# A change to a kernel

A Trainium2 kernel in raw Bass. Each change is traced through the code before it is run; then its result is given, and at the end why.

## The inputs

From the reference program:

~~~python
kernel_name = 'mk_macaron_d1_jaxref_r8_c379bd'
_drawn_inputs = setup_inputs
def setup_inputs(seed: int=0):
    np.random.seed(seed)
    _w = jnp.asarray
    def _L0_attn_setup():
        import jax, jax.numpy as jnp
        import numpy as np
        import math
        DIM = 128
        NUM_HEADS = 16
        HEAD_DIM = DIM // NUM_HEADS
        MAX_BIAS = 8.0
        SCALE = HEAD_DIM ** (-0.5)
        def _alibi_slopes(n):
            def pow2(n):
                start = 2.0 ** (-2.0 ** (-(math.log2(n) - 3)))
                return [start * start ** i for i in range(n)]
            if math.log2(n).is_integer():
                return pow2(n)
            c = 2 ** math.floor(math.log2(n))
            return pow2(c) + _alibi_slopes(2 * c)[0::2][:n - c]
        def _rotate_half(t):
            t1, t2 = jnp.split(t, 2, axis=-1)
            return jnp.concatenate([-t2, t1], axis=-1)
        key = jax.random.key(seed)
        k1, k2, k3, k4 = jax.random.split(key, 4)
        B, N, C = (2, 256, DIM)
        x = jax.random.normal(k1, (B, N, C), dtype=jnp.float32)
        qkv_w = jax.random.normal(k2, (3 * C, C), dtype=jnp.float32) * C ** (-0.5)
        proj_w = jax.random.normal(k3, (C, C), dtype=jnp.float32) * C ** (-0.5)
        proj_b = jax.random.normal(k4, (C,), dtype=jnp.float32) * 0.01
        slopes = jnp.asarray(np.array(_alibi_slopes(NUM_HEADS), dtype=np.float32))
        return {'x': x, 'qkv_w': qkv_w, 'proj_w': proj_w, 'proj_b': proj_b, 'slopes': slopes}
    _L0_attn_in = _L0_attn_setup()
    def _L0_ffn_setup():
        import jax, jax.numpy as jnp
        import numpy as np
        D = 128
        F = 352
        E = 8
        TOP_K = 2
        key = jax.random.key(seed)
        ks = jax.random.split(key, 6)
        std = 0.02
        x = jax.random.normal(ks[0], (2, 256, D), dtype=jnp.float32)
        router_w = jax.random.normal(ks[1], (D, E), dtype=jnp.float32) * std
        w1 = jax.random.normal(ks[2], (E, D, F), dtype=jnp.float32) * std
        v1 = jax.random.normal(ks[3], (E, D, F), dtype=jnp.float32) * std
        w2 = jax.random.normal(ks[4], (E, F, D), dtype=jnp.float32) * std
        bias = jnp.zeros((D,), dtype=jnp.float32)
        return {'x': x, 'router_w': router_w, 'w1': w1, 'v1': v1, 'w2': w2, 'bias': bias}
    _L0_ffn_in = _L0_ffn_setup()
    _d = {'L0_attn_x': _L0_attn_in['x'], 'L0_attn_qkv_w': _L0_attn_in['qkv_w'], 'L0_attn_proj_w': _L0_attn_in['proj_w'], 'L0_attn_proj_b': _L0_attn_in['proj_b'], 'L0_attn_slopes': _L0_attn_in['slopes'], 'L0_ffn_router_w': _L0_ffn_in['router_w'], 'L0_ffn_w1': _L0_ffn_in['w1'], 'L0_ffn_v1': _L0_ffn_in['v1'], 'L0_ffn_w2': _L0_ffn_in['w2'], 'L0_ffn_bias': _L0_ffn_in['bias']}
    _x0 = _d['L0_attn_x']
    _d['L0_attn_x'] = jax.random.normal(jax.random.fold_in(jax.random.key(seed), 1), (8, 256, 128), dtype=_x0.dtype)
    del _x0
    return _d
def setup_inputs(seed=0):
    import zlib
    import numpy as np
    out = dict(_drawn_inputs(seed))
    spreads = {'L0_ffn_bias': (0.0, 0.1)}
    factors = {'L0_attn_proj_b': 5.756,
     'L0_ffn_router_w': 8.0,
     'L0_ffn_w1': 8.0,
     'L0_ffn_v1': 8.0,
     'L0_ffn_w2': 8.0}
    for name, (base, spread) in spreads.items():
        noise = np.random.default_rng([zlib.crc32(name.encode()), seed]).standard_normal(out[name].shape)
        drawn = base * np.exp(spread * noise) if base else spread * noise
        out[name] = jnp.asarray(drawn.astype(out[name].dtype))
    for name, factor in factors.items():
        out[name] = (out[name] * factor).astype(out[name].dtype)
    return out
~~~

## The kernel

This version passes the check below. Parts that the changes do not touch are left out, as marked.

~~~python
from contextlib import ExitStack
import concourse.bass as bass
from concourse import mybir
F32 = mybir.dt.float32
F32R = mybir.dt.float32r
BF16 = mybir.dt.bfloat16
U32 = mybir.dt.uint32
I32 = mybir.dt.int32
ALU = mybir.AluOpType
ACT = mybir.ActivationFunctionType
AX = mybir.AxisListType
B, N, D = 8, 256, 128
P = 128
TB = N // P
NT = B * TB
H, HD = 16, 8
E, F = 8, 352
EPS = 1e-5
REG = B * N + 2 * P
NB = (2 * B * N + E * (P - 1)) // P
GS = 3
NG = NB // GS
SPARE = NB - 2 * B * N // P
BLOCK_ROWS = E * REG // P + SPARE
# ... lines 25 to 34 stand in the diff
CHUNKS = [(4, 4), (2, 8)]
S1_SLOTS = [2, 2, 2, 2, 2, 2, 1, 1, 1, 1, 0, 0, 0, 0, 0, 0]
S1_FIRST = [sum(S1_SLOTS[:s]) for s in range(16)]
def macaron(nc, x, small_w, w1, v1, w2, ffn_bias, proj_b, slopes, ident, dist, dist_t, rope, expert_ids,
            far, ones_rows, out):
    ctx = ExitStack()
    with ctx:
        ctx.enter_context(nc.allow_low_precision(reason="exact splits"))
        def sb(name, shape, dt=F32):
            return ctx.enter_context(nc.sbuf_tensor(name, shape, dt))
        def sem(name):
            return ctx.enter_context(nc.semaphore(name))
        def sems(name, n):
            return [ctx.enter_context(nc.semaphore(f"{name}{i}")) for i in range(n)]
        xres = sb("xres", [P, NT, D])
# ... lines 50 to 52 left out
        stage = sb("stage", [P, RING * TB * 4 * N])
        stage_up = stage[:, 0:E * 2 * F].rearrange("p (e f) -> p e f", e=E)
        dist_sb, dist_t_sb = stage[:, E * 2 * F:E * 2 * F + P], stage[:, E * 2 * F + P:E * 2 * F + 2 * P]
        far_v = stage[0:H, 0:2 * N].rearrange("p (s n) -> p s n", s=2)
# ... lines 57 to 64 stand in the diff
        idn, idn_r = sb("idn", [P, P]), sb("idn_r", [P, P], F32R)
        xbT_hi = [sb(f"xbT_hi{i}", [P, GS * P], F32R) for i in range(2)]
# ... lines 67 to 90 stand in the diff
        slope_col = sb("slope_col", [H, 1])
        ids = sb("ids", [P, TB, E])
        bst = sb("bst", [P, NT, 6])
        mv = sb("mv", [P, NT, 2])
        rstd = sb("rstd", [P, NT])
        nmr = sb("nmr", [P, NT])
        mhalf = sb("mhalf", [P, 4])
        top = sb("top", [P, NT, 8])
        ix = sb("ix", [P, 4, 8], U32)
# ... lines 100 to 108 stand in the diff
        pos = sb("pos", [P, 2, NT], U32)
        wts = [sb(f"wts{r}", [P, NT, 2]) for r in range(2)]
        ex = sb("ex", [P, NT, 8])
        sm, rs = sb("sm", [P, NT]), sb("rs", [P, NT])
        nm = sb("nm", [P, TB, H])
        rden = sb("rden", [P, 2, 4 * TB * 2, 1])
        own, own_lo = sb("own", [P, E]), sb("own_lo", [P, E])
        zoff = sb("zoff", [P, 1])
        zscrap = sb("zscrap", [P, 1])
# ... lines 118 to 137 stand in the diff
        psS1, psS2, psO, psD, psA = bank[0:2], bank[2:5], bank[5], bank[6], bank[7]
        xin = sems("xin", 4)
        idn_landed, trig_landed, small_landed, const_landed = (sem(n) for n in (
            "idn_landed", "trig_landed", "small_landed", "const_landed"))
# ... lines 142 to 148 stand in the diff
        LNS = ("f1", "at", "f2")
        stats_done = [sem(f"stats_done_{w}") for w in LNS]
        mean_done = [sem(f"mean_done_{w}") for w in LNS]
        rstd_done = [sem(f"rstd_done_{w}") for w in LNS]
        eps_done = [sem(f"eps_done_{w}") for w in LNS]
        nmr_done = [sem(f"nmr_done_{w}") for w in LNS]
        xn_done = [sem(f"xn_done_{w}") for w in LNS]
        xT_full = [sem(f"xT_full_{w}") for w in LNS]
# ... lines 157 to 166 stand in the diff
        comb = sems("comb", 2)
        v_full_at, v_copied, qk_full, cos_done, sin_done = (sem(n) for n in (
            "v_full_at", "v_copied", "qk_full", "cos_done", "sin_done"))
        split_step = sem("split_step")
# ... lines 171 to 189 left out
        def _(sp):
# ... lines 191 to 195 left out
            sp.dma_start(dist_t_sb, dist_t).then_inc(trig_landed, 16)
            sp.dma_start(ids[:, :, :], expert_ids).then_inc(ids_landed, 16)
            for e in range(E):
                sp.dma_start(stage_up[:, e, 0:F], w1[e]).then_inc(up_landed[e], 16)
# ... lines 200 to 209 stand in the diff
            sp.dma_start(hbias[:, :], ffn_bias.partition_broadcast(P)).then_inc(const_landed, 16)
            sp.dma_start(pbias[:, :], proj_b.partition_broadcast(P)).then_inc(const_landed, 16)
            sp.dma_start(rope_sb[:, :, :], rope).then_inc(const_landed, 16)
            def blocks(r):
# ... lines 214 to 218 left out
                else:
                    for i in range(2):
                        sp.wait_ge(scat2[i], 16 * 2 * NT // 2)
                rows = []
                for g in range(2):
                    rows += loaded(mybir.EngineType.SP, tab_r, g, BLOCK_ROWS - 1)
# ... lines 225 to 233 stand in the diff
                    if n % GS == 0 and n + XB < first + NB:
# ... lines 235 to 255 stand in the diff
                for i in range(RING):
                    sp.dma_start(ks[i][QK_ROWS:QK_ROWS + 3, :, :], d_far[:, 0]).then_inc(rows_landed, 16)
# ... lines 258 to 266 stand in the diff
                    for s, dst in ((0, q), (1, k)):
                        for t, pair in enumerate(PAIRS):
                            if pair[s] == level:
                                sp.dma_start(dst[t * HD:(t + 1) * HD, :, :], lev[:, level, s, :]
                                             ).then_inc(stack_landed[b % RING], 16)
            def max_rows(b):
# ... lines 273 to 276 left out
                sp.dma_start(q[S1_ROWS + 1:S2_ROWS, :, :], ml[:, 1, :]).then_inc(mrow_landed, 16)
            blocks(0)
            stack(0)
# ... lines 280 to 285 stand in the diff
                    max_rows(b + 1)
            blocks(1)
            for b in range(B):
                sp.wait_ge(comb[1], (b + 1) * 4)
# ... lines 290 to 292 left out
        def _(pool):
            def rstd_of(w, c, first_tile, tiles):
# ... lines 295 to 300 left out
                pool.wait_ge(rstd_done[w], c + 1)
                nc.gpsimd.tensor_tensor(nmr[:, t], nmr[:, t], rstd[:, t], ALU.mult).then_inc(nmr_done[w], 1)
# ... lines 303 to 326 stand in the diff
                nc.gpsimd.tensor_tensor(rc, rc, rsn, ALU.add).then_inc(split_step, 1)
                pool.wait_ge(split_step, b * 5 + 2)
# ... lines 329 to 364 stand in the diff
            nc.gpsimd.tensor_tensor(own[:, :], above, below, ALU.mult).then_inc(zmem, 1)
            pool.wait_ge(zmem, 5)
            nc.gpsimd.tensor_tensor(own_lo[:, :], own[:, :], raw, ALU.mult).then_inc(zmem, 1)
            nc.gpsimd.memset(ones[:, :], 1.0).then_inc(pool_const, 1)
# ... lines 369 to 379 left out
            nc.gpsimd.iota(tri8[:, :, :], [[1, E], [-1, E]], base=0, channel_multiplier=0,
                           allow_small_or_imprecise_dtypes=True).then_inc(pool_const, 1)
            nc.gpsimd.memset(mhalf[:, :], -0.5).then_inc(pool_const, 1)
            pool.wait_ge(pool_const, 12)
# ... lines 384 to 423 stand in the diff
            rstd_of(1, 2, 4, TB)
# ... lines 425 to 450 stand in the diff
            act.dma_start(wsm[:, :], small_w).then_inc(small_landed, 16)
            def ln_apply(w, c, first_tile, tiles, dst):
                act.wait_ge(nmr_done[w], c + 1)
                for t in range(first_tile, first_tile + tiles):
                    nc.scalar.activation(dst(t), xres[:, t, :], ident_f, bias=nmr[:, t:t + 1],
                                         scale=rstd[:, t:t + 1]).then_inc(xn_done[w], 1)
# ... lines 457 to 475 left out
            def blocks(r):
                first, last = r * NB, r * NB + NB
                xbT_high(first // GS)
                for n in range(first, last + 2):
                    if n < last:
# ... lines 481 to 483 left out
                        nc.scalar.activation(gel[:, n % 2, :], up_a[n % 2][:, 0:F], gelu).then_inc(gelu_done, 1)
                    if n % GS == 1 and n + 2 < last:
# ... lines 486 to 497 stand in the diff
                act.wait_ge(split_step, b * 5 + 2 * level + 1)
                if level == 0 and b:
                    act.wait_ge(stack_landed[(b - 1) % RING], ((b - 1) // RING + 1) * 16 * 2 * len(PAIRS))
# ... lines 501 to 520 left out
            def aT_copy(b):
                act.wait_ge(aT_full, b + 1)
# ... lines 523 to 529 stand in the diff
                    xT_copy(0, c - 1, xT1[(c - 1) % 2], bank[6 + (c - 1) % 2][:, :])
            up_high(0)
            act.wait_ge(idn_landed, 16)
            nc.scalar.activation(idn_r[:, :], idn[:, :], copy).then_inc(idn_r_done, 1)
# ... lines 534 to 550 left out
            for b in range(B + 1):
                for s in range(16):
# ... lines 553 to 566 left out
                    if s == 7 and b + 2 < B:
                        part(b + 2, 1)
# ... lines 569 to 575 stand in the diff
                        max_high(b + 1)
                    if s == 12 and b >= 1:
                        xT_copy(2, b - 1, xT, psA[:, 0:N])
# ... lines 579 to 584 left out
        def _(dve):
# ... lines 586 to 607 left out
            def route_pos(r, c, rank):
                T = CHUNKS[r][0]
                dve.wait_ge(rank_full[r], c + 1)
                nc.vector.tensor_tensor(base[:, 0:T, :], rank[:, 0:T, :], run[r][:, c % 2, None, :].broadcast_to([P, T, E]),
                                        ALU.add).then_inc(rt[r], 1)
                nc.vector.tensor_tensor(run[r][:, (c + 1) % 2, :], rank[:, T, :], run[r][:, c % 2, :], ALU.add).then_inc(rt[r], 1)
                dve.wait_ge(rt[r], rt_at(r, c, 2 * T + 4))
                nc.vector.tensor_tensor(sel[:, :, 0:T, :], oh[:, :, c * T:(c + 1) * T, :], base[:, None, 0:T, :].broadcast_to([P, 2, T, E]),
# ... lines 616 to 621 stand in the diff
                nc.vector.tensor_tensor(tgt, end[:, :, None].broadcast_to([P, E, 16]), thr[:, :, :], ALU.is_gt
                                        ).then_inc(tab[r], 1)
                dve.wait_ge(tab[r], 1)
                nc.vector.tensor_reduce(nb, tgt, AX.X, ALU.add).then_inc(tab[r], 1)
# ... lines 626 to 638 left out
                nc.vector.tensor_reduce(trow, tlm, AX.X, ALU.add).then_inc(tab[r], 1)
                dve.wait_ge(tab[r], 8)
                nc.vector.tensor_tensor(tab_r[:, :, 0:GS], trow.rearrange("p (g k) -> p g k", k=GS),
# ... lines 642 to 661 stand in the diff
                dve.wait_ge(zstep[r], 1)
                nc.vector.tensor_reduce(zrow[:, :], own_lo[:, :], AX.X, ALU.add).then_inc(zstep[r], 1)
                dve.wait_ge(zstep[r], 2)
# ... lines 665 to 701 left out
            def blocks(r):
                first, last = r * NB, r * NB + NB
# ... lines 704 to 720 left out
            def near_low(i, h):
                dve.wait_ge(near_hi_done, i * H + h + 1)
                nc.vector.scalar_tensor_tensor(near_lo[i][:, h, :], dist_t_sb if i else dist_sb, slope8[:, h:h + 1],
                                               near_hi[i][:, h, :].bitcast(F32), ALU.mult, ALU.subtract).then_inc(near_done, 1)
            def combine(r, b):
# ... lines 726 to 737 stand in the diff
                if b:
                    dve.wait_ge(split_step, b * 5)
                nc.vector.tensor_tensor(rc, psA[:, :].rearrange("p (s n) -> p s n", s=2),
                                        rope_sb[:, 0:1, :].broadcast_to([P, 2, N]), ALU.mult).then_inc(cos_done, 1)
                for half in range(2):
                    src, dst = slice(half * 64, half * 64 + 64), slice(64 - half * 64, 128 - half * 64)
# ... lines 744 to 779 left out
            dve.wait_ge(pool_const, 13)
            dve.wait_ge(zmem, 6)
            nc.vector.tensor_reduce(zoff[:, :], own_lo[:, :], AX.X, ALU.add).then_inc(zoff_done, 1)
# ... lines 783 to 794 stand in the diff
            blocks(0)
            def combined_stats(b):
                dve.wait_ge(comb[0], 4 * b + 4)
# ... lines 798 to 810 left out
            for b in range(B + 1):
                for s in range(16):
# ... lines 813 to 832 left out
                        route_top(1, b - 1, lg)
                    if s == 15 and b >= 1:
# ... lines 835 to 841 stand in the diff
                combine(1, b)
        @block.tensor
        def _(pe):
# ... lines 845 to 860 left out
            def blocks(r):
                experts = []
                first, last = r * NB, r * NB + NB
                def xbT(g):
                    experts.extend(loaded(mybir.EngineType.PE, tab_e, g - r * NG, E - 1))
                    for n in range(GS * g, GS * g + GS):
                        pe.wait_ge(xb_landed[n % XB], 16 * (n // XB + 1))
# ... lines 868 to 874 stand in the diff
                def up(n, dst, a, done):
                    s = slice((n % GS) * P, (n % GS + 1) * P)
                    hi, lo = xbT_hi[(n // GS) % 2][:, s], xbT_lo[(n // GS) % 2][:, s]
# ... lines 878 to 915 left out
            def ln_T(w, b, src):
                pe.wait_ge(xn_done[w], 2 * b + 2)
                for t in range(TB):
                    i = nc.tensor.transpose(psA[:, t * P:(t + 1) * P], src(t), idn[:, :])
                i.then_inc(xT_full[w], 1)
# ... lines 921 to 1003 left out
            for c in range(6):
                if c < 4:
                    if c >= 2:
# ... lines 1007 to 1013 stand in the diff
                if 1 <= c < 5:
                    logits(0, c - 1, xT1[(c - 1) % 2], bank[c - 1][:, 0:32])
# ... lines 1016 to 1027 left out
            for b in range(B + 1):
                for s in range(16):
# ... lines 1030 to 1055 left out
                        out_T(b, 0)
                    if s == 11 and b >= 1:
                        if b + 2 < B:
# ... lines 1059 to 1065 stand in the diff
                        ranks(1, b - 1, rank)
            blocks(1)
def _constants():
    import numpy as np
    ident = np.eye(P, dtype=np.float32)
    pos = np.arange(N)
# ... lines 1072 to 1082 left out
    rows = np.stack([pos >= P] * 3 + [pos < P] * 3 + [pos >= 0] * 2).astype(np.dtype("bfloat16"))
    rows = np.broadcast_to(rows[:, None, :], (8, H, N))
    return [np.ascontiguousarray(a) for a in (ident, dist, dist.T, rope, ids, far, rows)]
def kernel(L0_attn_x, L0_attn_qkv_w, L0_attn_proj_w, L0_attn_proj_b, L0_attn_slopes, L0_ffn_router_w, L0_ffn_w1,
# ... lines 1087 to 1094 left out
    ident, dist, dist_t, rope, ids, far, rows = _constants()
# ... lines 1096 to 1106 left out
~~~

## The check

Each version is built for the chip and then run in the instruction-level simulator with its race detector on. The run must end, and the outputs must be finite and agree with the reference within bounds. A version can fail by a data race, a semaphore race, a deadlock, NaN or inf, wrong values, a read of memory that it has not written, or a refusal by the build. The simulator fills memory that was never written with NaN and refuses most reads of bytes that still belong to an earlier tile.

## Change 1, to the kernel above

~~~diff
--- before.py
+++ after.py
@@ -25,10 +25,14 @@
 ZG = 8
 FCH = [(0, 128), (128, 128), (256, 96)]
 XB, YS = 6, 3
+XW = D + 1
+ZR = ZG + 1 + SPARE
+SCRAP = 2 * B * N
+YP_ROWS = SCRAP + P * ZR
 PAIRS = [(0, 0), (1, 0), (2, 0), (0, 1), (1, 1), (0, 2)]
 QK_ROWS = len(PAIRS) * HD
-S1_ROWS = 66
-S2_ROWS = 68
+S1_ROWS = QK_ROWS + 6
+S2_ROWS = S1_ROWS + 2
 VW = 32
 RING = 3
 CQ, CK, CV, CP, CR, CEND = 0, 128, 256, 384, 512, 520
@@ -57,8 +61,11 @@
         probs = stage[:, :].rearrange("p (g k h n) -> p g k h n", g=RING, k=TB, h=4)
         near_hi = [sb(f"near_hi{i}", [P, H, P], F32R) for i in range(2)]
         near_lo = [sb(f"near_lo{i}", [P, H, P], F32R) for i in range(2)]
-        qs = [sb(f"qs{i}", [P, H, N], BF16) for i in range(RING)]
-        ks = [sb(f"ks{i}", [P, H, N], BF16) for i in range(RING)]
+        qk_rows = sb("qk_rows", [P, 2 * RING, H, N], BF16)
+        qs, ks = [qk_rows[:, i] for i in range(RING)], [qk_rows[:, RING + i] for i in range(RING)]
+        qk_f = qk_rows[:, :, :, :].rearrange("p a h n -> p (a h n)").bitcast(F32)
+        xn1 = qk_f[:, 0:NT * 2 * XW].rearrange("p (t k w) -> p t k w", t=NT, k=2)
+        zero_rows1 = qk_f[:, 4608:4608 + ZR * XW].rearrange("p (z w) -> p z w", w=XW)
         ml = qs[0][96:96 + H, 0:2, :]
         vaug = sb("vaug", [P, RING, TB, H, HD + 1])
         rope_sb = sb("rope_sb", [P, 2, N])
@@ -67,24 +74,27 @@
         xbT_lo = [sb(f"xbT_lo{i}", [P, GS * P], F32R) for i in range(2)]
         lev = sb("lev", [P, 3, 2, N], BF16)
         far_l = lev[0:H]
-        xn2 = sb("xn2", [P, 2, TB, D])
-        scr = sb("scr", [P, 3328])
+        xn2 = sb("xn2", [P, 2, TB, XW])
+        scr = sb("scr", [P, 3336])
         def cut(a, n):
             return scr[:, a:a + n]
-        xn1 = cut(0, NT * D).rearrange("p (t d) -> p t d", t=NT)
         xT1 = [cut(2304 + 512 * i, 512) for i in range(2)]
-        xb = cut(0, XB * P).rearrange("p (s d) -> p s d", s=XB)
-        gel = cut(768, 2 * F).rearrange("p (s f) -> p s f", s=2)
-        hid = cut(1472, 2 * F).rearrange("p (s f) -> p s f", s=2)
-        hTs = cut(2176, 2 * 384).rearrange("p (s f) -> p s f", s=2)
-        ysb = cut(2944, YS * P).rearrange("p (s d) -> p s d", s=YS)
+        xb = cut(0, XB * XW).rearrange("p (s d) -> p s d", s=XB)
+        gel = cut(776, 2 * F).rearrange("p (s f) -> p s f", s=2)
+        hid = cut(1480, 2 * F).rearrange("p (s f) -> p s f", s=2)
+        hTs = cut(2184, 2 * 384).rearrange("p (s f) -> p s f", s=2)
+        ysb = cut(2952, YS * P).rearrange("p (s d) -> p s d", s=YS)
         rc = cut(0, 2 * N).rearrange("p (s n) -> p s n", s=2)
         rsn = cut(512, 2 * N).rearrange("p (s n) -> p s n", s=2)
         oT = cut(1024, 512)
         xT = cut(1536, N)
         att = cut(1792, N).rearrange("p (t d) -> p t d", t=TB)
         xnat = cut(2048, N).rearrange("p (t d) -> p t d", t=TB)
-        grow = cut(2304, 4 * 2 * D).rearrange("p (s k d) -> p s k d", s=4, k=2)
+        grow = cut(2304, 2 * TB * D).rearrange("p (k t d) -> p k t d", k=2, t=TB)
+        xn2_again = cut(2816, 2 * TB * XW).rearrange("p (s t w) -> p s t w", s=2, t=TB)
+        early = stage[:, 2 * N:2 * N + 3 * 2 * TB * D].rearrange("p (b k t d) -> p b k t d", b=3, k=2, t=TB)
+        late = stage[:, 0:NT * 2 * D].rearrange("p (b k t d) -> p b k t d", b=B, k=2, t=TB)
+        dest = sb("dest", [P, 2 * NB], U32)
         hbias, pbias = sb("hbias", [P, D]), sb("pbias", [P, D])
         tri, ones = sb("tri", [P, P], BF16), sb("ones", [P, P], BF16)
         slope8 = sb("slope8", [P, H])
@@ -100,9 +110,6 @@
         ixf = sb("ixf", [P, 4, 2])
         oh = sb("oh", [P, 2, NT, E], BF16)
         sel = sb("sel", [P, 2, 4, E])
-        shift = sb("shift", [P, 2, E])
-        posy = sb("posy", [P, 2, NT], U32)
-        yoff = sb("yoff", [P, 2, NT])
         ohb = [sb(f"ohb{r}", [P, CHUNKS[r][0] + 1, E], BF16) for r in range(2)]
         base = sb("base", [P, 4, E])
         run = [sb(f"run{r}", [P, 2, E]) for r in range(2)]
@@ -118,20 +125,18 @@
         zrow, zat, zend, zaway = sb("zrow", [P, 1]), sb("zat", [P, 1]), sb("zend", [P, 1]), sb("zaway", [P, 1])
         zgroup = sb("zgroup", [P, 1], U32)
         zpos = sb("zpos", [P, 2, 1], U32)
-        zeros = [qs[1][:, :, :].rearrange("p h n -> p (h n)").bitcast(F32), qs[2][:, :, :].rearrange("p h n -> p (h n)").bitcast(F32)]
+        zero_rows2 = qk_f[:, 4096:4096 + (ZG + 1) * XW].rearrange("p (z w) -> p z w", w=XW)
         thr, tri8 = sb("thr", [P, E, 16]), sb("tri8", [P, E, E])
         ig = sb("ig", [1, NB])
-        moved = [xn2[:, :, :, :].rearrange("p a t d -> p (a t d)")[:, 0:2 * NT * E].rearrange("p (k t e) -> p k t e", k=2, t=NT),
-                 cut(1472, 2 * NT * E).rearrange("p (k t e) -> p k t e", k=2, t=NT)]
-        tgt = scr[:, 2304:2432].rearrange("p (e j) -> p e j", e=E)
-        tsel = scr[:, 2432:2496].rearrange("p (e j) -> p e j", e=E)
-        nb, m16, ends = scr[:, 2496:2504], scr[0:1, 2504:2512], scr[:, 2512:2520]
-        tle = scr[0:1, 2520:2832].rearrange("p (n e) -> p n e", e=E)
-        tlm = scr[0:1, 2832:3144].rearrange("p (n e) -> p n e", e=E)
-        trow = scr[0:1, 3144:3144 + NB]
+        tgt = scr[:, 0:128].rearrange("p (e j) -> p e j", e=E)
+        tsel = scr[:, 128:192].rearrange("p (e j) -> p e j", e=E)
+        nb, m16, ends = scr[:, 192:200], scr[0:1, 200:208], scr[:, 208:216]
+        tle = scr[0:1, 216:528].rearrange("p (n e) -> p n e", e=E)
+        tlm = scr[0:1, 528:840].rearrange("p (n e) -> p n e", e=E)
+        trow = scr[0:1, 840:840 + NB]
         tab_e, tab_r = sb("tab_e", [1, NG, 4], I32), sb("tab_r", [1, NG, 4], I32)
-        xs = [nc.dram_tensor(f"xs{r}", (BLOCK_ROWS * P + P, D), F32, kind="Internal").ap() for r in range(2)]
-        ys = [nc.dram_tensor(f"ys{r}", (NB * P, D), F32, kind="Internal").ap() for r in range(2)]
+        xs = [nc.dram_tensor(f"xs{r}", (BLOCK_ROWS * P + P, XW), F32, kind="Internal").ap() for r in range(2)]
+        yp = [nc.dram_tensor(f"yp{r}", (YP_ROWS, D), F32, kind="Internal").ap() for r in range(2)]
         d_far = nc.dram_tensor("d_far", (3, 2, H, N), BF16, kind="Internal").ap()
         bank = [ctx.enter_context(nc.psum_tensor(f"bank{i}", [P, 512], F32)) for i in range(8)]
         up_a, up_v, psH, psX = bank[0:2], bank[2:4], bank[4:7], bank[7]
@@ -142,7 +147,7 @@
         up_landed = sems("up_landed", E)
         down_landed, far_landed, ids_landed = sem("down_landed"), sem("far_landed"), sem("ids_landed")
         wu_hi_done, wu_lo_done, idn_r_done = sem("wu_hi_done"), sem("wu_lo_done"), sem("idn_r_done")
-        tri_done, pool_const, zero_done, pv_clean = sem("tri_done"), sem("pool_const"), sem("zero_done"), sem("pv_clean")
+        tri_done, pool_const, vaug_done, pv_clean = sem("tri_done"), sem("pool_const"), sem("vaug_done"), sem("pv_clean")
         slope_done, near_hi_done, near_done, far_step = (sem(n) for n in (
             "slope_done", "near_hi_done", "near_done", "far_step"))
         far_out, rows_landed, bias_added, half_done = sem("far_out"), sem("rows_landed"), sem("bias_added"), sem("half_done")
@@ -157,10 +162,12 @@
         xT_done = [sem(f"xT_done_{w}") for w in LNS]
         lg_full, rt, rank_full, pos_done = sems("lg_full", 2), sems("rt", 2), sems("rank_full", 2), sems("pos_done", 2)
         zstep, zero_landed, zfill, zmem = sems("zstep", 2), sems("zero_landed", 2), sem("zfill"), sem("zmem")
-        zoff_done, spare_landed, ypos_done = sem("zoff_done"), sem("spare_landed"), sem("ypos_done")
+        zoff_done, spare_landed = sem("zoff_done"), sem("spare_landed")
+        numbered, again_done, numbers_at = sem("numbered"), sems("again_done", 2), sem("numbers_at")
         gate_step, gate_exp, tab = sems("gate_step", 2), sems("gate_exp", 2), sems("tab", 2)
         scat1, scat2 = sem("scat1"), sems("scat2", 2)
-        xb_landed, y_stored, g_landed = sems("xb_landed", XB), sems("y_stored", YS), sems("g_landed", 4)
+        xb_landed, y_stored, dest_done = sems("xb_landed", XB), sems("y_stored", YS), sem("dest_done")
+        early_landed, g_landed, late_landed = sems("early_landed", 3), sem("g_landed"), sems("late_landed", B)
         xbT_full, xbT_hi_done, xbT_lo_done, a_full, v_full, gelu_done, hid_done = (sem(n) for n in (
             "xbT_full", "xbT_hi_done", "xbT_lo_done", "a_full", "v_full", "gelu_done", "hid_done"))
         hT_full, hTs_done, y_full, y_copied = (sem(n) for n in ("hT_full", "hTs_done", "y_full", "y_copied"))
@@ -200,10 +207,10 @@
                 sp.dma_start(stage_up[:, e, F:2 * F], v1[e]).then_inc(up_landed[e], 16)
             for k, (f, w) in enumerate(FCH):
                 sp.dma_start(wd[0:w, :, k, :], w2[:, f:f + w, :].rearrange("e p d -> p e d")).then_inc(down_landed, 16)
-            sp.wait_ge(zmem, 1)
+            sp.wait_ge(numbered, 3)
             for r in range(2):
                 sp.dma_start(xs[r][E * REG:E * REG + SPARE * P, :].rearrange("(k p) d -> p k d", p=P),
-                             zeros[0][:, 0:SPARE * P].rearrange("p (k d) -> p k d", k=SPARE)).then_inc(spare_landed, 16)
+                             zero_rows1[:, ZG + 1:ZR, :]).then_inc(spare_landed, 16)
             sp.dma_start(dist_sb, dist).then_inc(const_landed, 16)
             sp.dma_start(slope8[:, :], slopes.partition_broadcast(P)).then_inc(const_landed, 16)
             sp.dma_start(slope_col[:, :], slopes.rearrange("(h o) -> h o", o=1)).then_inc(const_landed, 16)
@@ -225,9 +232,6 @@
                 first = r * NB
                 def load(n):
                     sp.dma_start(xb[:, n % XB, :], xs[r][bass.ds(rows[n - first] * P, P), :]).then_inc(xb_landed[n % XB], 16)
-                def store(n):
-                    sp.wait_ge(y_copied, n + 1)
-                    sp.dma_start(ys[r][(n - first) * P:(n - first + 1) * P, :], ysb[:, n % YS, :]).then_inc(y_stored[n % YS], 16)
                 for n in range(first, first + XB):
                     load(n)
                 for n in range(first, first + NB):
@@ -235,21 +239,29 @@
                         rows += loaded(mybir.EngineType.SP, tab_r, (n + XB - first) // GS, BLOCK_ROWS - 1)
                     if n + XB < first + NB:
                         sp.wait_ge(xbT_full, n // GS + 1)
+                        sp.wait_ge(dest_done, n // GS + 1)
                         load(n + XB)
-                    if n == 33:
+                    if n == 6:
+                        far_in()
+                    if n == 30:
                         far_rows()
-                    if n >= first + 3:
-                        store(n - 3)
-                for n in range(first + NB - 3, first + NB):
-                    store(n)
-            def far_rows():
+                for s in range(YS):
+                    sp.wait_ge(y_stored[s], 16 * NB // YS * (r + 1))
+                for b in range(3 if r == 0 else B):
+                    if r == 0:
+                        sp.dma_start(early[:, b], pairs(r, b)).then_inc(early_landed[b], 16)
+                    else:
+                        sp.dma_start(late[:, b], pairs(r, b)).then_inc(late_landed[b], 16)
+            def pairs(r, b):
+                return yp[r][b * 2 * N:(b + 1) * 2 * N, :].rearrange("(k t p) d -> p k t d", k=2, p=P)
+            def far_in():
                 sp.wait_ge(wu_lo_done, 1)
                 sp.dma_start(far_v, far).then_inc(far_landed, 16)
-                sp.wait_ge(zero_done, 2 * RING)
                 for i in range(RING):
                     sp.dma_start(qs[i][QK_ROWS:QK_ROWS + 3, :, :], ones_rows[0:3]).then_inc(rows_landed, 16)
                     sp.dma_start(ks[i][QK_ROWS + 3:QK_ROWS + 6, :, :], ones_rows[3:6]).then_inc(rows_landed, 16)
                     sp.dma_start(ks[i][S1_ROWS:S2_ROWS, :, :], ones_rows[6:8]).then_inc(rows_landed, 16)
+            def far_rows():
                 sp.wait_ge(far_step, 5)
                 sp.dma_start(d_far.rearrange("l s h n -> h l s n"), far_l).then_inc(far_out, 16)
                 sp.wait_ge(far_out, 16)
@@ -258,9 +270,7 @@
                     sp.dma_start(qs[i][QK_ROWS + 3:QK_ROWS + 6, :, :], d_far[:, 1]).then_inc(rows_landed, 16)
             def stack(b):
                 q, k = qs[b % RING], ks[b % RING]
-                if b < RING:
-                    sp.wait_ge(zero_done, 2 * RING)
-                else:
+                if b >= RING:
                     sp.wait_ge(s2_full, 16 * (b - RING + 1))
                 for level, made in ((0, 2), (1, 4), (2, 5)):
                     sp.wait_ge(split_step, b * 5 + made)
@@ -280,6 +290,10 @@
             stack(1)
             max_rows(0)
             for b in range(B):
+                if b + 3 < B:
+                    if b:
+                        sp.wait_ge(comb[0], 4 * (b + 3))
+                    sp.dma_start(grow, pairs(0, b + 3)).then_inc(g_landed, 16)
                 if b + 2 < B:
                     stack(b + 2)
                 if b + 1 < B:
@@ -303,24 +317,33 @@
             def scatter(r, c, src, landed):
                 tiles = CHUNKS[r][0]
                 pool.wait_ge(pos_done[r], c + 1)
+                pool.wait_ge(again_done[r], c + 1)
                 for t in range(c * tiles, (c + 1) * tiles):
                     for k in range(2):
                         nc.gpsimd.indirect_dma_start(
                             out=xs[r][:, :], out_offset=bass.IndirectOffsetOnAxis(ap=pos[:, k, t:t + 1], axis=0),
-                            in_=src(t), in_offset=None).then_inc(landed, 16)
-            def gather(r, tile):
-                n = r * NT + tile
-                if tile >= 4:
-                    pool.wait_ge(comb[r], 2 * (tile - 3))
-                for k in range(2):
-                    nc.gpsimd.indirect_dma_start(
-                        out=grow[:, n % 4, k, :], out_offset=None, in_=ys[r][:, :],
-                        in_offset=bass.IndirectOffsetOnAxis(ap=posy[:, k, tile:tile + 1], axis=0)
-                    ).then_inc(g_landed[n % 4], 16)
-            def all_stored(r):
-                pool.wait_ge(ypos_done, 5 * r + 5)
-                for s in range(YS):
-                    pool.wait_ge(y_stored[s], 16 * NB // YS * (r + 1))
+                            in_=src(t, k), in_offset=None).then_inc(landed, 16)
+            def destinations(g):
+                for n in range(GS * g, GS * g + GS):
+                    pool.wait_ge(xb_landed[n % XB], 16 * (n // XB + 1))
+                s = GS * g % XB
+                nc.gpsimd.tensor_copy(dest[:, GS * g:GS * g + GS], xb[:, s:s + GS, D].bitcast(U32)).then_inc(dest_done, 1)
+            def y_scatter(r, n):
+                pool.wait_ge(y_copied, n + 1)
+                pool.wait_ge(dest_done, n // GS + 1)
+                nc.gpsimd.indirect_dma_start(
+                    out=yp[r][:, :], out_offset=bass.IndirectOffsetOnAxis(ap=dest[:, n:n + 1], axis=0),
+                    in_=ysb[:, n % YS, :], in_offset=None).then_inc(y_stored[n % YS], 16)
+            def number_pairs(b):
+                if b >= 2:
+                    pool.wait_ge(scat2[b % 2], 64 * (b // 2))
+                for k, dst in ((0, xn2), (1, xn2_again)):
+                    nc.gpsimd.iota(dst[:, b % 2, :, D].bitcast(U32), [[P, TB]], base=b * 2 * N + k * N, channel_multiplier=1
+                                   ).then_inc(numbers_at, 1)
+            def copy_again(b):
+                pool.wait_ge(xn_done[2], 2 * b + 2)
+                nc.gpsimd.tensor_copy(xn2_again[:, b % 2, :, 0:D], xn2[:, b % 2, :, 0:D]).then_inc(again_done[1], 1)
+                pool.wait_ge(numbers_at, 2 * b + 2)
             def split_qk(b):
                 pool.wait_ge(cos_done, b + 1)
                 pool.wait_ge(sin_done, b * 2 + 2)
@@ -329,36 +352,40 @@
                 nc.gpsimd.tensor_tensor(rc, rc, lev[:, 0], ALU.subtract).then_inc(split_step, 1)
                 pool.wait_ge(split_step, b * 5 + 4)
                 nc.gpsimd.tensor_tensor(lev[:, 2], rc, lev[:, 1], ALU.subtract).then_inc(split_step, 1)
+            def zero_scatter(r):
+                zeros = zero_rows2 if r else zero_rows1
+                pool.wait_ge(zstep[r], 9)
+                pool.wait_ge(numbered, 4 if r else 3)
+                nc.gpsimd.indirect_dma_start(
+                    out=xs[r][:, :], out_offset=bass.IndirectOffsetOnAxis(ap=zpos[:, 0, :], axis=0),
+                    in_=zeros[:, ZG, :], in_offset=None).then_inc(zero_landed[r], 16)
+                nc.gpsimd.indirect_dma_start(
+                    out=xs[r].rearrange("(g z) d -> g (z d)", z=ZG),
+                    out_offset=bass.IndirectOffsetOnAxis(ap=zpos[:, 1, :], axis=0),
+                    in_=zeros[:, 0:ZG, :].rearrange("p z w -> p (z w)"), in_offset=None).then_inc(zero_landed[r], 16)
             def project_bias(b):
                 pool.wait_ge(xn_done[1], 2 * b + 2)
                 nc.gpsimd.tensor_tensor(xres[:, 2 * b:2 * b + 2, :], xres[:, 2 * b:2 * b + 2, :],
                                         pbias[:, None, :].broadcast_to([P, TB, D]), ALU.add).then_inc(pb_added, 1)
-            def add_ffn_bias(r):
-                if r == 0:
-                    nc.gpsimd.tensor_scalar(hbias[:, :], hbias[:, :], 0.5, None, ALU.mult).then_inc(half_done, 1)
-                    pool.wait_ge(half_done, 1)
-                pool.wait_ge(xn_done[2 * r], NT)
-                for q in range(4):
-                    nc.gpsimd.tensor_tensor(xres[:, 4 * q:4 * q + 4, :], xres[:, 4 * q:4 * q + 4, :],
-                                            hbias[:, None, :].broadcast_to([P, 4, D]), ALU.add).then_inc(bias_added, 1)
-            def zero_scatter(r):
-                pool.wait_ge(zstep[r], 9)
-                if r == 1:
-                    pool.wait_ge(zfill, 1)
-                nc.gpsimd.indirect_dma_start(
-                    out=xs[r][:, :], out_offset=bass.IndirectOffsetOnAxis(ap=zpos[:, 0, :], axis=0),
-                    in_=zeros[r][:, 0:D], in_offset=None).then_inc(zero_landed[r], 16)
-                nc.gpsimd.indirect_dma_start(
-                    out=xs[r].rearrange("(g z) d -> g (z d)", z=ZG),
-                    out_offset=bass.IndirectOffsetOnAxis(ap=zpos[:, 1, :], axis=0),
-                    in_=zeros[r][:, 0:ZG * D], in_offset=None).then_inc(zero_landed[r], 16)
-            nc.gpsimd.memset(zeros[0][:, 0:ZG * D], 0.0).then_inc(zmem, 1)
+            def add_ffn_bias(r, q):
+                if q == 0:
+                    if r == 0:
+                        nc.gpsimd.tensor_scalar(hbias[:, :], hbias[:, :], 0.5, None, ALU.mult).then_inc(half_done, 1)
+                        pool.wait_ge(half_done, 1)
+                    pool.wait_ge(xn_done[2 * r], NT)
+                nc.gpsimd.tensor_tensor(xres[:, 4 * q:4 * q + 4, :], xres[:, 4 * q:4 * q + 4, :],
+                                        hbias[:, None, :].broadcast_to([P, 4, D]), ALU.add).then_inc(bias_added, 1)
+            nc.gpsimd.memset(zero_rows1, 0.0).then_inc(zmem, 1)
             raw, above, below = sel[:, 0, 0, :], sel[:, 0, 1, :], sel[:, 0, 2, :]
             nc.gpsimd.iota(raw, [[-16, E]], base=0, channel_multiplier=1,
                            allow_small_or_imprecise_dtypes=True).then_inc(zmem, 1)
             nc.gpsimd.iota(zscrap[:, :], [[0, 1]], base=BLOCK_ROWS * P, channel_multiplier=1,
                            allow_small_or_imprecise_dtypes=True).then_inc(pool_const, 1)
             pool.wait_ge(zmem, 2)
+            nc.gpsimd.iota(zero_rows1[:, :, D].bitcast(U32), [[1, ZR]], base=SCRAP, channel_multiplier=ZR).then_inc(numbered, 1)
+            for t in range(TB):
+                nc.gpsimd.iota(xn1[:, t::TB, :, D].bitcast(U32), [[2 * N, B], [N, 2]], base=t * P, channel_multiplier=1
+                               ).then_inc(numbered, 1)
             nc.gpsimd.tensor_scalar(above, raw, 0.0, None, ALU.is_ge).then_inc(zmem, 1)
             nc.gpsimd.tensor_scalar(below, raw, 16.0, None, ALU.is_lt).then_inc(zmem, 1)
             pool.wait_ge(zmem, 4)
@@ -384,40 +411,37 @@
             nc.gpsimd.tensor_scalar(tri8[:, :, :], tri8[:, :, :], 0.0, None, ALU.is_ge).then_inc(pool_const, 1)
             for c in range(4):
                 rstd_of(0, c, 4 * c, 4)
+            nc.gpsimd.memset(vaug[:, :, :, :, :], 1.0).then_inc(vaug_done, 1)
+            pool.wait_ge(numbered, 3)
             for c in range(4):
-                scatter(0, c, lambda t: xn1[:, t, :], scat1)
+                scatter(0, c, lambda t, k: xn1[:, t, k, :], scat1)
             zero_scatter(0)
             pool.wait_ge(const_landed, 16 * 6)
+            pool.wait_ge(trig_landed, 16)
             nc.gpsimd.tensor_scalar(slope8[:, :], slope8[:, :], 8.0, None, ALU.mult).then_inc(slope_done, 1)
-            pool.wait_ge(slope_done, 1)
-            pool.wait_ge(trig_landed, 16)
-            for i, d in ((0, dist_sb), (1, dist_t_sb)):
-                for h in range(H):
-                    nc.gpsimd.tensor_scalar(near_hi[i][:, h, :], d, slope8[:, h:h + 1], None, ALU.mult).then_inc(near_hi_done, 1)
-            for i in range(RING):
-                if i == 1:
-                    pool.wait_ge(zero_landed[0], 32)
-                    pool.wait_ge(spare_landed, 32)
-                for rows in (qs[i], ks[i]):
-                    nc.gpsimd.memset(rows[0:96, :, :].rearrange("p h n -> p (h n)").bitcast(F32), 0.0).then_inc(zero_done, 1)
-            nc.gpsimd.memset(vaug[:, :, :, :, :], 1.0).then_inc(zero_done, 1)
-            pool.wait_ge(far_landed, 16)
-            nc.gpsimd.tensor_scalar(far_v, far_v, slope_col[:, :], 8.0, ALU.mult, ALU.mult).then_inc(far_step, 1)
-            pool.wait_ge(far_step, 1)
-            nc.gpsimd.tensor_copy(far_l[:, 0], far_v).then_inc(far_step, 1)
-            pool.wait_ge(far_step, 2)
-            nc.gpsimd.tensor_tensor(far_v, far_v, far_l[:, 0], ALU.subtract).then_inc(far_step, 1)
-            pool.wait_ge(far_step, 3)
-            nc.gpsimd.tensor_copy(far_l[:, 1], far_v).then_inc(far_step, 1)
-            pool.wait_ge(far_step, 4)
-            nc.gpsimd.tensor_tensor(far_l[:, 2], far_v, far_l[:, 1], ALU.subtract).then_inc(far_step, 1)
-            add_ffn_bias(0)
-            all_stored(0)
-            for t in range(4):
-                gather(0, t)
+            destinations(0)
+            for n in range(NB):
+                if n % GS == 0 and n + GS < NB:
+                    destinations(n // GS + 1)
+                y_scatter(0, n)
+                if n == 14:
+                    pool.wait_ge(far_landed, 16)
+                    nc.gpsimd.tensor_scalar(far_v, far_v, slope_col[:, :], 8.0, ALU.mult, ALU.mult).then_inc(far_step, 1)
+                if n == 15:
+                    pool.wait_ge(far_step, 1)
+                    nc.gpsimd.tensor_copy(far_l[:, 0], far_v).then_inc(far_step, 1)
+                if n == 16:
+                    pool.wait_ge(far_step, 2)
+                    nc.gpsimd.tensor_tensor(far_v, far_v, far_l[:, 0], ALU.subtract).then_inc(far_step, 1)
+                if n == 17:
+                    pool.wait_ge(far_step, 3)
+                    nc.gpsimd.tensor_copy(far_l[:, 1], far_v).then_inc(far_step, 1)
+                if n == 18:
+                    pool.wait_ge(far_step, 4)
+                    nc.gpsimd.tensor_tensor(far_l[:, 2], far_v, far_l[:, 1], ALU.subtract).then_inc(far_step, 1)
+                if 19 <= n < 23:
+                    add_ffn_bias(0, n - 19)
             rstd_of(1, 0, 0, TB)
-            gather(0, 4)
-            gather(0, 5)
             rstd_of(1, 1, 2, TB)
             project_bias(0)
             split_qk(0)
@@ -425,26 +449,31 @@
             project_bias(1)
             split_qk(1)
             for b in range(B + 1):
-                if b + 3 < B:
-                    gather(0, 2 * b + 6)
-                    gather(0, 2 * b + 7)
                 if b + 2 < B:
                     project_bias(b + 2)
                     split_qk(b + 2)
                 if b >= 1:
+                    number_pairs(b - 1)
                     rstd_of(2, b - 1, 2 * b - 2, TB)
                 if b + 3 < B:
                     rstd_of(1, b + 3, 2 * b + 6, TB)
                 if b == B - 2:
                     pool.wait_ge(s2_full, 16 * (B - 2))
-                    nc.gpsimd.memset(zeros[1][:, 0:ZG * D], 0.0).then_inc(zfill, 1)
+                    nc.gpsimd.memset(zero_rows2, 0.0).then_inc(zfill, 1)
+                    pool.wait_ge(zfill, 1)
+                    nc.gpsimd.iota(zero_rows2[:, :, D].bitcast(U32), [[1, ZG + 1]], base=SCRAP, channel_multiplier=ZR
+                                   ).then_inc(numbered, 1)
                 if b >= 1:
-                    scatter(1, b - 1, lambda t: xn2[:, (t // TB) % 2, t % TB, :], scat2[(b - 1) % 2])
+                    copy_again(b - 1)
+                    scatter(1, b - 1, lambda t, k: (xn2_again if k else xn2)[:, (t // TB) % 2, t % TB, :], scat2[(b - 1) % 2])
             zero_scatter(1)
-            add_ffn_bias(1)
-            all_stored(1)
-            for t in range(NT):
-                gather(1, t)
+            destinations(NG)
+            for n in range(NB, 2 * NB):
+                if n % GS == 0 and n + GS < 2 * NB:
+                    destinations(n // GS + 1)
+                y_scatter(1, n)
+                if NB + 4 <= n < NB + 8:
+                    add_ffn_bias(1, n - NB - 4)
         @block.scalar
         def _(act):
             copy, gelu, exp, ident_f = ACT.Copy, ACT.Gelu, ACT.Exp, ACT.Identity
@@ -486,12 +515,19 @@
                         xbT_high(n // GS + 1)
                     if n >= first + 2:
                         y_copy(n - 2)
+                    if 1 <= n <= 2 * H:
+                        near_high((n - 1) // H, (n - 1) % H)
+            def near_high(i, h):
+                if i == 0 and h == 0:
+                    act.wait_ge(slope_done, 1)
+                nc.scalar.activation(near_hi[i][:, h, :], dist_t_sb if i else dist_sb, ident_f, scale=slope8[:, h:h + 1]
+                                     ).then_inc(near_hi_done, 1)
             def values(b):
                 act.wait_ge(v_full_at, b + 1)
                 if b >= RING:
                     act.wait_ge(pv_full, 4 * (b - RING + 1))
                 if b == 0:
-                    act.wait_ge(zero_done, 2 * RING + 1)
+                    act.wait_ge(vaug_done, 1)
                 nc.scalar.activation(vaug[:, b % RING, :, :, 0:HD],
                                      psA[:, N:2 * N].rearrange("p (t h d) -> p t h d", t=TB, h=H), copy).then_inc(v_copied, 1)
             def part(b, level):
@@ -523,7 +559,7 @@
                 nc.scalar.activation(xT, psD[:, 0:N], copy).then_inc(aT_done, 1)
             for c in range(5):
                 if c < 4:
-                    ln_apply(0, c, 4 * c, 4, lambda t: xn1[:, t, :])
+                    ln_apply(0, c, 4 * c, 4, lambda t: xn1[:, t, 0, 0:D])
                 if c >= 1:
                     if c >= 3:
                         act.wait_ge(lg_full[0], c - 2)
@@ -569,7 +605,7 @@
                     if s == 10 and b >= 1:
                         if b >= 3:
                             act.wait_ge(scat2[(b - 1) % 2], 64 * ((b - 1) // 2))
-                        ln_apply(2, b - 1, 2 * b - 2, TB, lambda t: xn2[:, (t // TB) % 2, t % TB, :])
+                        ln_apply(2, b - 1, 2 * b - 2, TB, lambda t: xn2[:, (t // TB) % 2, t % TB, 0:D])
                     if s == 10 and b < B:
                         oT_copy(b, 0)
                     if s == 11 and b + 1 < B:
@@ -616,6 +652,9 @@
                                         ALU.mult).then_inc(rt[r], 1)
                 dve.wait_ge(rt[r], rt_at(r, c, 2 * T + 6))
                 nc.vector.tensor_reduce(pos[:, :, c * T:(c + 1) * T], sel[:, :, 0:T, :], AX.X, ALU.add).then_inc(pos_done[r], 1)
+            def copy_again(c):
+                dve.wait_ge(xn_done[0], 4 * c + 4)
+                nc.vector.tensor_copy(xn1[:, 4 * c:4 * c + 4, 1, 0:D], xn1[:, 4 * c:4 * c + 4, 0, 0:D]).then_inc(again_done[0], 1)
             def block_table(r):
                 end = run[r][:, 0, :]
                 dve.wait_ge(rt[r], rt_at(r, CHUNKS[r][1], 0))
@@ -642,20 +681,6 @@
                                         ig[:, :].rearrange("p (g k) -> p g k", k=GS), ALU.add).then_inc(tab[r], 1)
                 nc.vector.tensor_reduce(tab_e[:, :, 0:GS], tle[:, :, 0:E - 1].rearrange("p (g k) e -> p g k e", k=GS), AX.X, ALU.add
                                         ).then_inc(tab[r], 1)
-            def result_rows(r):
-                dve.wait_ge(tab[r], 10)
-                dve.wait_ge(pos_done[r], CHUNKS[r][1])
-                nc.vector.tensor_tensor(shift[:, 0, :], ends, nb, ALU.subtract).then_inc(ypos_done, 1)
-                dve.wait_ge(ypos_done, 5 * r + 1)
-                nc.vector.scalar_tensor_tensor(shift[:, 1, :], shift[:, 0, :], float(P), thr[:, :, 0], ALU.mult, ALU.subtract
-                                               ).then_inc(ypos_done, 1)
-                dve.wait_ge(ypos_done, 5 * r + 2)
-                nc.vector.tensor_tensor(moved[r], oh[:, :, :, :], shift[:, 1, None, None, :].broadcast_to([P, 2, NT, E]),
-                                        ALU.mult).then_inc(ypos_done, 1)
-                dve.wait_ge(ypos_done, 5 * r + 3)
-                nc.vector.tensor_reduce(yoff[:, :, :], moved[r], AX.X, ALU.add).then_inc(ypos_done, 1)
-                dve.wait_ge(ypos_done, 5 * r + 4)
-                nc.vector.tensor_tensor(posy[:, :, :], yoff[:, :, :], pos[:, :, :], ALU.add).then_inc(ypos_done, 1)
             def zero_rows(r):
                 dve.wait_ge(rt[r], rt_at(r, CHUNKS[r][1], 0))
                 nc.vector.tensor_tensor(own_lo[:, :], own[:, :], run[r][:, 0, :], ALU.mult).then_inc(zstep[r], 1)
@@ -726,12 +751,20 @@
                 if b == 0:
                     dve.wait_ge(gate_step[r], 4)
                     dve.wait_ge(bias_added, 4 * r + 4)
-                for t in range(2 * b, 2 * b + 2):
-                    dve.wait_ge(g_landed[t % 4], 32 * ((r * NT + t) // 4 + 1))
-                    for k in range(2):
+                if r == 1:
+                    dve.wait_ge(late_landed[b], 16)
+                    rows = late[:, b]
+                elif b < 3:
+                    dve.wait_ge(early_landed[b], 16)
+                    rows = early[:, b]
+                else:
+                    dve.wait_ge(g_landed, 16 * (b - 2))
+                    rows = grow
+                for k in range(2):
+                    for t in range(2 * b, 2 * b + 2):
                         if k:
-                            dve.wait_ge(comb[r], 2 * t + 1)
-                        nc.vector.scalar_tensor_tensor(xres[:, t, :], grow[:, t % 4, k, :], wts[r][:, t, k:k + 1], xres[:, t, :],
+                            dve.wait_ge(comb[r], 4 * b + t % 2 + 1)
+                        nc.vector.scalar_tensor_tensor(xres[:, t, :], rows[:, k, t % 2, :], wts[r][:, t, k:k + 1], xres[:, t, :],
                                                        ALU.mult, ALU.add).then_inc(comb[r], 1)
             def rotate(b):
                 dve.wait_ge(qk_full, b + 1)
@@ -783,12 +816,12 @@
             dve.wait_ge(zoff_done, 1)
             for c in range(4):
                 route_top(0, c, bank[c][:, 0:32])
+                copy_again(c)
                 if c == 1:
                     up_low(0)
                 route_pos(0, c, bank[c][:, 64:104].rearrange("p (t e) -> p t e", e=E))
             block_table(0)
             zero_rows(0)
-            result_rows(0)
             gates(0, 0)
             for e in range(1, E):
                 up_low(e)
@@ -835,7 +868,6 @@
                         route_pos(1, b - 1, rank)
             block_table(1)
             zero_rows(1)
-            result_rows(1)
             gates(1, 0)
             blocks(1)
             for b in range(B):
@@ -868,7 +900,7 @@
                     if g:
                         pe.wait_ge(xbT_lo_done, g)
                     for k in range(GS):
-                        i = nc.tensor.transpose(psX[:, k * P:(k + 1) * P], xb[:, (GS * g + k) % XB, :], idn[:, :])
+                        i = nc.tensor.transpose(psX[:, k * P:(k + 1) * P], xb[:, (GS * g + k) % XB, 0:D], idn[:, :])
                     i.then_inc(xbT_full, 1)
                 def moving(n, a):
                     return wu[:, bass.ds(experts[n - first], 1), a:a + F].rearrange("p o f -> p (o f)")
@@ -1007,7 +1039,7 @@
                         pe.wait_ge(xT_done[0], c - 1)
                     pe.wait_ge(xn_done[0], 4 * c + 4)
                     for t in range(4):
-                        i = nc.tensor.transpose(bank[6 + c % 2][:, t * P:(t + 1) * P], xn1[:, 4 * c + t, :], idn[:, :])
+                        i = nc.tensor.transpose(bank[6 + c % 2][:, t * P:(t + 1) * P], xn1[:, 4 * c + t, 0, 0:D], idn[:, :])
                     i.then_inc(xT_full[0], 1)
                 if c == 1:
                     pe.wait_ge(small_landed, 16)
@@ -1059,7 +1091,7 @@
                             pe.wait_ge(sin_done, 2 * b + 6)
                         if b >= 2:
                             pe.wait_ge(rt[1], rt_at(1, b - 1, 0))
-                        ln_T(2, b - 1, lambda t: xn2[:, (b - 1) % 2, t, :])
+                        ln_T(2, b - 1, lambda t: xn2[:, (b - 1) % 2, t, 0:D])
                     if s == 13 and b >= 1:
                         logits(1, b - 1, xT, lg)
                     if s == 15 and b >= 1:
~~~

### Trace

1. Hunks in order.
- Constants: XW=129, ZR, SCRAP, YP_ROWS; S1_ROWS 66→54, S2_ROWS 68→56.
- `qk_rows` merges qs/ks; `xn1` and `zero_rows1` alias it.
- xn2 and scr widen; xb to ysb are recut; grow is reshaped; `xn2_again`, `early`, `late`, `dest` appear.
- shift/posy/yoff go; `zero_rows2` appears; tables move to scr 0; ys becomes `yp`.
- Semaphores are renamed or added.
- SP: spare source, store removed, far_in/far_rows split, bulk result loads, stack without zero_done, grow loads.
- Pool: gathers become y_scatter plus destinations; number_pairs, copy_again; zeroing removed; bias adds spread out.
- ACT: near_high. DVE: copy_again, result_rows removed, combine order. PE: 0:D slices.

2. Sizes. NB=(4096+1016)//128=39, SPARE=7, ZR=16, YP_ROWS=4096+2048=6144. `qk_rows` holds 12288 words per partition, 2048 per slot. xn1 takes 16·2·129=4128 words, so 0..4128; zero_rows1 is 4608..6672 (qs[2], ks[0]); zero_rows2 is 4096..5257 (qs[2] only). xb 774≤776, gel to 1480, hid to 2184, hTs to 2952, ysb to 3336; xn2_again 2816..3332; early 512..2048; late 0..4096 of 6144. All fit. New bytes are dest 312, xn2 16 and scr 32, against 320 removed.

3. Row numbers. xn1 gets 512b+256k+128t+p. `number_pairs` gives b·512+k·256+128t+p. `pairs` reads "(k t p)" in that order, and combine weights by k. Zero rows carry 4096+16p+z, at most 6143; z=8 serves the single-row scatter, 0..7 the groups, 9..15 the spares, so no row is shared. The numbers travel as bits through F32 copies, and `destinations` copies U32 to U32; values below 2^24 stay exact even through fp32. All 4096 real rows of yp are written, and the scrap is never read.

4. Are qs/ks rows 54..95 now read unwritten? Rows 0..47 come from stack, 48..53 from far_in and far_rows (both halves on q and k), k rows 54..55 from `ones_rows[6:8]`, and q row 55 from max_rows. The write of q row 54 lies in lines 273 to 276, not printed. The matmuls' row slices are unprinted too; the S1_ROWS/S2_ROWS names bound the printed writes.

5. Do far_in's writes into qs/ks meet readers of xn1 or the zero rows? far_in runs at n=6 inside blocks(0). scatter(0) waits again_done and pos_done, hence after the DVE copy and PE transposes. blocks(0) must wait for scat1, zero_landed[0] and spare_landed, since its loads read those xs rows. That branch is in lines 214 to 218, unseen; its `else` waits the scat2 counterpart. No printed line breaks the order.

6. zero_rows2 is filled after `s2_full` 96, meaning images 0..5. Slot 2 serves images 2 and 5 only, so its last reader is done. zero_scatter(1) waits numbered 4. Spares wait numbered 3, which follows the pool's zmem 2 wait.

7. Tables at scr 0..879. For r=0 xn1 has left scr. For r=1 they lie over rc/rsn: split_qk(7) precedes stack(7), S1, the output, the logits and the ranks that block_table(1) depends on. xb loads then overwrite tle; block_table is ahead of zero_rows on the strictly FIFO DVE queue, zstep 9 gates zero_scatter, and the loads read rows that it writes.

8. Loop on Pool. destinations(0); n=0: destinations(1), blocks 3..5 preloaded; n=3: destinations(2) needs loads 6..8, which need xbT_full 1 and dest_done 1, already given. n=36: n+GS=39 is not below 39, so no extra group. y_scatter(38) uses group 12. For r=1, destinations(13) reads slot 39%6=3, 3..5. Reload of xb slot n waits for group n//3 on both readers. y_stored gets 13 scatters per slot per round, 208 and 416, matching SP's `16 * NB // YS * (r + 1)`.

9. Far path: Pool n=14 waits far_landed, issued by SP at n=6 after dest_done 3, given at Pool n=3. SP n=30 waits far_step 5 (Pool n=18), after dest_done 11 (Pool n=27). far_v occupies stage 0..512, expert 0's region, and wu_lo_done 1 covers it; early starts at 512. No cycle there.

10. Does early (stage 512..2048, inside probs group 0) still get read when image 0's exp writes probs? combine(0,2) is the last reader. SP issues max_rows(0) after stack(1), which waits split_qk(1); Pool runs rstd_of(1, 2, ...) before split_qk(1), and that needs image 2's stats, after `dve.wait_ge(comb[0], 4 * b + 4)`. S2 of image 0 needs max_rows(0), so the exp comes later.

11. grow: image 3 loads at b=0, after all r=0 y_stored, so hTs is dead. b=1 waits comb[0] 16, images 0..3 combined; b=4 waits 28 for image 7. SP stalls only on combine(0,b+2), which depends on an earlier grow load, while stack(b+2) follows. The exact DVE placement is unprinted; Pool's rstd_of(1,b+3) in iteration b places combine(0,b+3) there.

12. combine's waits: b=0 gives comb 1, 2 for k=0; k=1 waits 1 for t=0 and 2 for t=1, the correct producer. b=7 waits 29 and 30.

13. xn2_again: image 2 waits scat2[0] 64, the four DMAs of image 0; image 7 waits scat2[1] 192. copy_again waits xn_done, and scatter waits again_done and pos_done. The bytes over ysb/hTs are free, because rstd_of(1,0) follows early_landed, which follows y_stored. blocks(1) waits all scat2 before reuse.

14. near_high: n=1..32 covers 32 planes. slope_done follows const_landed 96 and trig_landed. near_low waits near_hi_done; its call sites are in unprinted lines, so whether DVE can stall ahead of ACT cannot be traced. vaug's memset is ordered by vaug_done. Removed result_rows waits guarded only posy.

15. Operand rules: Pool touches only SBUF. The Trainium skill's GPSIMD page says consecutive Pool instructions are no barrier; destinations, number_pairs and far_step each have a wait before use. Spare, zero and y scatters have 129-wide or 128-wide rows matching xs and yp.

16. Weighing. No printed line yields a fault. The riskiest new access is early under probs, closed by rstd_of(1, 2) standing before split_qk(1) and stack(1) before max_rows(0). Residual risk is in near_low's unprinted placement and the unprinted SP wait on the spares, a hang or a race. A pass is forecast.

Verdict before the run: it passes the check (chance of passing: 78 in 100).

### Result

The version passed the check. It also gave the right result on a Trainium2 chip.

## Why change 1 passed

A near version failed with a data race:

~~~text
RaceCondition: Single-core race (core 0)
WRITE(scr) without proper synchronization with prior op READ(scr) that updates scat20 to 224, but this WRITE only waited on scat20 >= 192. The prior op is SDMA packets on SWDGE queue 0 (qPoolDynamic) engines 0,1,2,3,4,5,6,7,8,9,10,11,12,13,14,15 (#98 on engine 0).
Prior Instruction I-1977 :  PL DMACopy out=[dt.float32@xs1_set:[[129, 19456], [1, 129]]] in=[dt.float32@scr_set+2816:[[3336, 128], [1, 129]], dt.uint32@pos_set+28:[[32, 128], [1, 1]], R[Pool_last_index_1975]] queue=qPoolDynamic mode=Copy oob_is_err=True cce_op=AluOpType.bypass single_packet=False ant_dge_precooked=False  update:S[scat20]+=16
[cut]
~~~

From that version to this one:

~~~diff
--- before.py
+++ after.py
@@ -129,10 +129,10 @@
         thr, tri8 = sb("thr", [P, E, 16]), sb("tri8", [P, E, E])
         ig = sb("ig", [1, NB])
-        tgt = scr[:, 2304:2432].rearrange("p (e j) -> p e j", e=E)
-        tsel = scr[:, 2432:2496].rearrange("p (e j) -> p e j", e=E)
-        nb, m16, ends = scr[:, 2496:2504], scr[0:1, 2504:2512], scr[:, 2512:2520]
-        tle = scr[0:1, 2520:2832].rearrange("p (n e) -> p n e", e=E)
-        tlm = scr[0:1, 2832:3144].rearrange("p (n e) -> p n e", e=E)
-        trow = scr[0:1, 3144:3144 + NB]
+        tgt = scr[:, 0:128].rearrange("p (e j) -> p e j", e=E)
+        tsel = scr[:, 128:192].rearrange("p (e j) -> p e j", e=E)
+        nb, m16, ends = scr[:, 192:200], scr[0:1, 200:208], scr[:, 208:216]
+        tle = scr[0:1, 216:528].rearrange("p (n e) -> p n e", e=E)
+        tlm = scr[0:1, 528:840].rearrange("p (n e) -> p n e", e=E)
+        trow = scr[0:1, 840:840 + NB]
         tab_e, tab_r = sb("tab_e", [1, NG, 4], I32), sb("tab_r", [1, NG, 4], I32)
         xs = [nc.dram_tensor(f"xs{r}", (BLOCK_ROWS * P + P, XW), F32, kind="Internal").ap() for r in range(2)]
~~~

The likeliest break was `block_table(1)`, whose scratch is in `scr` beside `xn2_again`. The second copies occupy words 2816 to 3332 and are the source of the k=1 indirect DMAs. `tle = scr[0:1, 216:528]` now ends at 528 and the last table, `trow = scr[0:1, 840:840 + NB]`, at 879, so no table byte meets them.

The near version had the tables at 2304 to 3183. There `tle` (2520 to 2832) crossed slot 0 (2816 to 3074), `tlm` (2832 to 3144) crossed both slots, and `trow` (3144 to 3183) crossed slot 1. I-1977 reads `scr_set+2816` with index `pos_set+28`: k=1, tile 12, image 6, slot 0, bringing `scat2[0]` from 208 to 224. The writer waited only for 192, the count that `number_pairs(6)` and `ln_apply(2, 6, ...)` wait for: images 0, 2 and 4. It is not named; a `block_table(1)` write, `tle` first, is likely, since only table addresses differ between the versions.

No printed wait makes `block_table(1)` follow image 6's scatter; SP waits for 256 only in `blocks(1)`. The deciding rule, from the code and message: a compute write to a DMA's source must be ordered after that DMA's completion, as by a wait for its completion count, or use other bytes. The DMA page likewise gives the full count as completion. Here the separation is by address, not by a wait.

The trace in hindsight. The forecast was right. Step 2 comes nearest: it places `xn2_again` at 2816 to 3332, and step 7 puts the tables at 0 to 879. Their separation follows, but no step states it or asks whether `block_table(1)` waits for image 6's and 7's scatters. Step 13 considers the rewriting of each slot by a later image and the `ysb`/`hTs` reuse, but not the tables, and step 16 names `early` as riskiest. 

Steps 4, 5, 7, 11 and 14 rest partly on left-out lines: the q row 54 write, the r=0 waits, the S1-to-ranks chain and the wait on zero rows, the `combine` placement, and the `near_low` calls. The pass settles, for this run, the doubts in steps 14 and 16 about `near_low` and the spares; it does not show which unprinted line orders them.

To carry over. When a change puts a new DMA source into a shared scratch buffer, compare its word range with every other view of that buffer, small tables included, and for each overlap find what orders a later write after the last DMA's completion, as by a wait for its full count.
